# A change to a kernel

A Trainium2 kernel in raw Bass. Each change is traced through the code before it is run; then its result is given, and at the end why.

## The inputs

From the reference program:

~~~python
kernel_name = 'mk_cond_seq_d1_seqx_r2_8215a7'
~~~

The reference program's inputs, by name, type and shape:

~~~text
x: float32 [4, 1024, 512]
cond_1024: float32 [4, 512]
L0_cond_g1: float32 [1]
L0_cond_g2: float32 [1]
L0_cond_gq: float32 [1]
L0_cond_gk: float32 [1]
L0_cond_Wqkv: float32 [1536, 512]
L0_cond_bqkv: float32 [1536]
L0_cond_Wproj: float32 [512, 512]
L0_cond_bproj: float32 [512]
L0_cond_Wfc1: float32 [2048, 512]
L0_cond_bfc1: float32 [2048]
L0_cond_Wfc2: float32 [512, 2048]
L0_cond_bfc2: float32 [512]
L0_cond_Wada: float32 [3072, 512]
L0_cond_bada: float32 [3072]
~~~

## The kernel

This version passes the check below. Parts that the changes do not touch are left out, as marked.

~~~python
from contextlib import ExitStack
import concourse.bass as bass
from concourse import mybir
F32 = mybir.dt.float32
F32R = mybir.dt.float32r
ALU = mybir.AluOpType
ACT = mybir.ActivationFunctionType
P = 128
B, T, D = 4, 1024, 512
H, DH = 16, 32
FF = 4 * D
KT = D // P
HG = P // DH
NG = H // HG
CH = 512
NH = T // CH
NT = T // P
CT = CH // P
NC = B * NH
STEPS = NH * NT
BSTEPS = NG * STEPS
ADDS = NT - 1
NM = FF // P
# ... lines 24 to 28 left out
NA_NOW = 2 * D // CH
NA_LATER = 6 * D // CH - NA_NOW
SAFE = 64.0
NU = 2 * NH
SEEN = HG * CH // P
XS = 3
AFTER = B * BSTEPS
def v_of(t, steps):
    return "v", 0, t, steps
def k_of(g, half, steps):
    return "k", g, half, steps
def q_of(g, half, steps):
    return "q", g, half, steps
def placed(step, b, products):
    plan = []
    for kind, g, x, steps in products:
        plan.append((step, steps, b, kind, g, x))
        step += steps
    return plan
def first_half(v_steps, steps):
# ... lines 49 to 57 stand in the diff
PLAN += placed(27, 1, [v_of(0, 2), v_of(1, 2), k_of(0, 0, 2), q_of(0, 0, 2), k_of(1, 0, 2), v_of(2, 2), q_of(1, 0, 2), k_of(2, 0, 2),
                       q_of(2, 0, 2), v_of(3, 2), k_of(3, 0, 2), q_of(3, 0, 2), k_of(0, 1, 2), q_of(0, 1, 2), v_of(4, 2), v_of(5, 2),
                       k_of(1, 1, 3), v_of(6, 2), q_of(1, 1, 3), k_of(2, 1, 2), v_of(7, 2), q_of(2, 1, 3), k_of(3, 1, 3), q_of(3, 1, 3)])
for b in range(2, B):
    PLAN += placed(BSTEPS * b - 48, b, first_half(2, 3) + SECOND_HALF)
FILL = {step + i: (p, kind, b, g, x, i, steps) for p, (step, steps, b, kind, g, x) in enumerate(PLAN) for i in range(steps)}
UNIT = [(b, g, kind, x) for _, _, b, kind, g, x in PLAN if kind != "v"]
UNIT_END = [step + steps - 1 for step, steps, _, kind, _, _ in PLAN if kind != "v"]
VTILE = [(b, x) for _, _, b, kind, _, x in PLAN if kind == "v"]
VOUT = {step + steps: n for n, (step, steps) in enumerate((s, c) for s, c, _, kind, _, _ in PLAN if kind == "v")}
NUMBER = [sum(1 for q in PLAN[:p] if (q[3] == "v") == (PLAN[p][3] == "v")) for p in range(len(PLAN))]
ROWS, COMPACT, INVERT, INVERTED, SPREAD, OUT = 1, 2, 5, 5, 6, 8
def at_row(when):
    return {NT * (hh + 1) + when: hh for hh in range(NC * NG - 1)}
ROWS_AT, COMPACT_AT, INVERT_AT, INVERTED_AT, SPREAD_AT, OUT_AT = (at_row(x) for x in (ROWS, COMPACT, INVERT, INVERTED, SPREAD, OUT))
# ... lines 73 to 79 stand in the diff
NORM += TURN[NT:]
HOUT += [step + 1 for step in TURN[NT:]]
SPLIT = [-19, -18, -17, -16, -15, -14, -13, -12] + [step + 1 for step in HOUT[NT:]]
# ... lines 83 to 96 stand in the diff
INV_AT, FIN_AT = ({step + after: n for step, n in SUM_AT.items()} for after in (1, 2))
STACK_LOAD = {}
# ... lines 99 to 105 stand in the diff
PRODUCT_OF_V = [p for p, x in enumerate(PLAN) if x[3] == "v"]
# ... lines 107 to 117 stand in the diff
    return max(units) + 1, VTILE.index((b, t)) + 1
def full(ap):
    return ap.bitcast(F32)
def build_setup(nc, sem, small, dram, mem, psum):
    wada, wstage, wq_hi, wq_lo = mem["wada"], mem["wstage"], mem["wq_hi"], mem["wq_lo"]
    cT, ce, cs, gains, tmp, bada, ada_row = (mem[x] for x in ("cT", "c_exp", "c_sigmoid", "gains", "tmp", "bada_cols", "ada_row"))
    mod, scale1, aux = mem["mod"], mem["scale1"], psum["aux"]
# ... lines 125 to 129 left out
    wada_in = [sem(f"wada_in{n}") for n in range(NA_NOW)]
# ... lines 131 to 135 left out
    def sync(sp, load_x):
        def load_gain(n):
            g = ("g1", "g2", "gq", "gk")[n]
            sp.dma_start(gains[:, n:n + 1], dram[g].rearrange("(a n) -> a n", a=1).broadcast_to([P, 1])).then_inc(gain_in[n], 16)
        def load_wada(n):
# ... lines 141 to 151 stand in the diff
    def gpsimd(pool):
        ident, bones = small["ident"], small["head_ones"]
        pool.memset(ident[:], 0.0).then_inc(zeroed, 1)
        pool.memset(bones[:], 0.0).then_inc(zeroed, 1)
        pool.memset(small["ones"][:], 1.0).then_inc(masks, 1)
        pool.memset(small["minus_half"][:], -0.5).then_inc(masks, 1)
        pool.memset(small["ln_bias"][:], LN_BIAS).then_inc(masks, 1)
        pool.memset(small["ln_floor"][:], LN_FLOOR).then_inc(masks, 1)
# ... lines 160 to 187 left out
    def tensor_row(pe, n):
        pe.wait_ge(silu_c, 1)
        pe.wait_ge(wada_in[n], 16)
        for k in range(KT):
            mm = nc.tensor.matmul(row_bank[n][0:B, :], silu[:, k, :], wada[:, n, k, :], start=(k == 0), stop=(k == KT - 1))
        mm.then_inc(row_mm, 1)
    def tensor_turn(pe):
        pe.wait_ge(row_moved, NA_NOW)
        for j in range(2 * KT):
            mm = nc.tensor.transpose(aux[:, j * B:(j + 1) * B], ada_row[0:B, j * P:(j + 1) * P], small["ident"][0:B, 0:B])
# ... lines 198 to 207 left out
        nc.vector.tensor_scalar(small["x_gain"][:], gains[:, 0:1], float(D) ** 0.5, None, ALU.mult).then_inc(gain_chain, 1)
# ... lines 209 to 238 left out
def build_attention(nc, sem, small, dram, mem, psum, mlp):
    h_hi, h_lo, v, k_stack, q_stack, probs, sums = (mem[x] for x in ("h_hi", "h_lo", "v", "k_stack", "q_stack", "probs", "sums"))
    raw, squares, norms, parts, inverse, compact, o_out = (mem[x] for x in ("raw", "squares", "norms", "parts", "inverse", "compact", "o_out"))
    xt, unused, h_full, v_bias, qk_bias, mod, scale1 = (mem[x] for x in ("xt", "unused", "h_full", "v_bias", "qk_bias", "mod", "scale1"))
    x_sq, x_sqc, x_inv, wq_hi, wq_lo = (mem[x] for x in ("x_sq", "x_sqc", "x_inv", "wq_hi", "wq_lo"))
# ... lines 244 to 250 left out
    x_in = [sem(f"x_in{s}") for s in range(XS)]
    stat, stat_clamped, inv_done, x_normed = sem("stat"), sem("stat_clamped"), sem("inv_done"), sem("x_normed")
    turned, h_moved, hi_done, lo_done = sem("turned"), sem("h_moved"), sem("hi_done"), sem("lo_done")
# ... lines 254 to 256 left out
    normed, part_hi, part_lo, parts_stored = sem("normed"), sem("part_hi"), sem("part_lo"), sem("parts_stored")
    k_in = [[sem(f"k_in{s}_{h}") for h in range(NH)] for s in range(2)]
    q_in = [sem(f"q_in{h}") for h in range(NH)]
    qk_mm, exp_done, pv_mm = sem("qk_mm"), sem("exp_done"), sem("pv_mm")
    added = sem("added")
    rs_mm, rows_moved, o_done, o_stored = sem("rs_mm"), sem("rows_moved"), sem("o_done"), sem("o_stored")
    rows_stored, compact_in, inverted = sem("rows_stored"), sem("compact_in"), sem("inverted")
    inverse_stored, inverse_in = sem("inverse_stored"), sem("inverse_in")
    ada_w_in = [sem(f"ada_w_in{i}") for i in range(NA_LATER)]
    ada_bias_in, ada_mm, ada_made, ada_stored = sem("ada_bias_in"), sem("ada_mm_later"), sem("ada_made"), sem("ada_stored_later")
# ... lines 267 to 273 stand in the diff
        return (h_moved if n % 2 == 0 else h_moved_too), n // 2 + 1
    def bank_of_product(p):
        return pv[0] if p < FIRST_PRODUCTS and p % 2 == 1 else gemm
# ... lines 277 to 296 stand in the diff
                dst, got = q_stack[half], q_in[half]
                if group >= 1:
                    sp.wait_ge(qk_mm, 2 * (STEPS * (group - 1) + NT * (half + 1)))
            for a in range(2):
                for c in range(2):
                    r = slice((2 * a + c) * DH, (2 * a + c + 1) * DH)
                    part = a if which == "k" else c
                    sp.dma_start(full(dst[r]), src[part]).then_inc(got, 16)
        def store_o(hh):
            sp.wait_ge(o_done, hh + 1)
            g = hh // NH % NG
            sp.dma_start(dram["heads_out"][hh // (NG * NH) * NH + hh % NH, g * P:(g + 1) * P, :], o_out[:]).then_inc(o_stored, 16)
        def store_rows(hh):
            sp.wait_ge(rows_moved, hh + 1)
            sp.dma_start(dram["rows"], inverse[0:P:DH, :]).then_inc(rows_stored, 16)
# ... lines 312 to 317 left out
        def spread_inverse(hh):
            sp.wait_ge(inverse_stored, 16 * (hh + 1))
            for h in range(HG):
                sp.dma_start(inverse[h * DH:(h + 1) * DH, :], dram["inverse"][h:h + 1, :].broadcast_to([DH, CH])).then_inc(inverse_in, 16)
        setup["sync"](sp, load_x)
        sp.dma_start(v_bias[:], dram["bqkv"][2 * D:3 * D].rearrange("(a n) -> a n", a=1).broadcast_to([P, D])).then_inc(const_in, 16)
        sp.dma_start(qk_bias[:], dram["bqkT"]).then_inc(const_in, 16)
        for L in range(START, AFTER + 1):
# ... lines 326 to 332 left out
                spread_inverse(SPREAD_AT[L])
            if L in XLOAD_AT:
# ... lines 335 to 344 stand in the diff
                    for h in range(NH):
                        sp.dma_start(dram["ada_c"].rearrange("(b h) n -> b h n", h=NH)[:, h, i * CH:(i + 1) * CH], o_out[r, :]).then_inc(ada_stored, 16)
            mlp_step(L)
        last = NC * NG - 1
# ... lines 349 to 354 left out
    def tensor(pe):
        mlp_last = mlp["tensor"](pe)
        issued = dict(squares=0, turns=0, rows=0)
        def qk(L, p):
            group, st = L // STEPS, L % STEPS
            half, j = st // NT, st % NT
# ... lines 361 to 371 left out
            for i in range(2):
                h = 2 * p + i
                mm = nc.tensor.matmul(scores[p][:, i, :], k_stack[s][:, h, j * P:(j + 1) * P], q_stack[half][:, h, :],
                                      start=True, stop=True)
            mm.then_inc(qk_mm, 1)
        def weigh(l):
# ... lines 378 to 386 left out
            for h in range(HG):
                mm = nc.tensor.matmul(pv[hh % NH][h * DH:(h + 1) * DH, :], v[b % 2][:, j, (g * HG + h) * DH:(g * HG + h + 1) * DH],
# ... lines 389 to 397 left out
        def row_sums(hh):
            pe.wait_ge(added, ADDS * (hh + 1))
            aux_free()
            for h in range(HG):
                mm = nc.tensor.matmul(aux[h * DH:(h + 1) * DH, :], small["ones"][:], sums[:, h, :], start=True, stop=True)
            mm.then_inc(rs_mm, 1)
            issued["rows"] += 1
        def sum_squares(n):
            pe.wait_ge(sq_done, n + 1)
            aux_free()
            nc.tensor.matmul(aux[:], small["head_ones"][:], squares[:], start=True, stop=True).then_inc(ss_mm, 1)
            issued["squares"] += 1
        def turn(n):
            pe.wait_ge(x_normed, n + 1)
            if n >= NT:
                aux_free()
            elif n >= CT:
# ... lines 415 to 421 stand in the diff
            earlier = p - 2 if p < FIRST_PRODUCTS else p - 1
            if p == FIRST_PRODUCTS:
                earlier = p - 1 if (p - 1) % 2 == 0 else p - 2
            if earlier >= 0:
                pe.wait_ge(v_moved if PLAN[earlier][3] == "v" else raw_done, NUMBER[earlier] + 1)
        def unit_products(p, which, b, g, half, lo, hi):
            at = (0 if which == "q" else D) + g * P
            c = slice(half * CH, (half + 1) * CH)
            terms = [(w, h, k) for k in range(KT) for w, h in ((wq_hi, h_hi), (wq_hi, h_lo), (wq_lo, h_hi))]
            if lo == 0:
                bank_free(p)
                pe.wait_ge(lo_done, b * NT + (half + 1) * CT)
                pe.wait_ge(setup["low"], 2 if which == "k" else 3)
            for n in range(lo, hi):
                w, h, k = terms[n]
                mm = nc.tensor.matmul(bank_of_product(p)[:], w[:, k, at:at + P], h[:, k, c], start=(n == 0), stop=(n == len(terms) - 1))
            if hi == len(terms):
                mm.then_inc(unit_mm, 1)
        def v_products(p, b, t, lo, hi):
# ... lines 441 to 446 left out
            for n in range(lo, hi):
                h, w, k = terms[n]
                mm = nc.tensor.matmul(bank_of_product(p)[:], h[:, k, c], w[:, k, 2 * D:3 * D], start=(n == 0), stop=(n == len(terms) - 1))
            if hi == len(terms):
                mm.then_inc(v_mm, 1)
        def fill(L, part):
            if L not in FILL:
                return
            p, kind, b, g, x, i, steps = FILL[L]
# ... lines 456 to 463 left out
        for L in range(START, AFTER):
# ... lines 465 to 490 left out
            if L == ADA_MM:
                for k in range(KT):
                    for i, r in enumerate(ada_rows):
                        if k == 0:
                            pe.wait_ge(ada_w_in[i], 16)
                        mm = nc.tensor.matmul(pv[1][r, :], silu[:, k, :], ada_w[i][:, k, :], start=(k == 0), stop=(k == KT - 1))
# ... lines 497 to 499 left out
    def scalar(act):
        mlp_step, mlp_last = mlp["scalar"](act)
        def logarithm(n):
# ... lines 503 to 505 left out
            nc.scalar.activation(norms[:], aux[:], ACT.Ln, scale=LN_SCALE, bias=small["ln_floor"][:]).then_inc(ln_done, 1)
        def inverse_root(n):
            act.wait_ge(ln_done, n + 1)
            nc.scalar.activation(norms[:], norms[:], ACT.Exp, scale=-0.5, bias=small["ln_bias"][:]).then_inc(norm_done, 1)
# ... lines 510 to 512 left out
                act.wait_ge(ss_mm, n)
            nc.scalar.activation(squares[:], raw[n % 2][:], ACT.Square).then_inc(sq_done, 1)
        def first_h_out(n):
# ... lines 516 to 523 stand in the diff
        def split_h(n):
            t = n % NT
            act.wait_ge(*moved(n))
# ... lines 527 to 531 left out
        def exponentials(L, p):
# ... lines 533 to 536 left out
            act.wait_ge(qk_mm, 2 * L + p + 1)
            nc.scalar.activation(probs[L % RING][:, 2 * p:2 * p + 2, :], scores[p][:], ACT.Exp,
                                 bias=small["shift"][:]).then_inc(exp_done, 1)
        def move_rows(hh):
# ... lines 541 to 543 left out
            else:
                act.wait_ge(ada_made, NA_LATER)
            nc.scalar.activation(inverse[:], aux[:], ACT.Copy).then_inc(rows_moved, 1)
        setup["scalar_first"](act)
        for L in range(START, AFTER):
            if L in ROW_MOVED:
                setup["scalar_row"](act, ROW_MOVED[L])
# ... lines 551 to 554 left out
            if L in SPLIT_W["act"]:
                setup["scalar_split"](act, SPLIT_W["act"][L])
            if L == ADA_LOAD:
# ... lines 558 to 563 stand in the diff
                act.wait_ge(ada_mm, 1)
            if L in INV_AT:
                logarithm(INV_AT[L])
# ... lines 567 to 590 left out
        for L in range(START, AFTER):
# ... lines 592 to 597 left out
    def vector(dve):
        mlp_step, mlp_last = mlp["vector"](dve)
        def add(l):
# ... lines 601 to 623 left out
        def raw_out(n):
            b, g, which, half = UNIT[n]
# ... lines 626 to 629 left out
            if n >= 2:
                dve.wait_ge(part_lo, n - 1)
            nc.vector.tensor_scalar(raw[n % 2][:], bank_of_product(PRODUCT_OF_UNIT[n])[:], qk_bias[:, col:col + 1], None, ALU.add).then_inc(raw_done, 1)
        def v_out(n):
# ... lines 634 to 636 left out
                dve.wait_ge(const_in, 32)
            if b >= 2:
                dve.wait_ge(pv_mm, BSTEPS * (b - 1))
# ... lines 640 to 656 stand in the diff
            bank = bank_of_turn(n)
# ... lines 658 to 665 stand in the diff
            mv.then_inc(h_moved, 1)
        def make_parts(n):
            r = raw[n % 2]
            dve.wait_ge(norm_done, n + 1)
# ... lines 670 to 683 stand in the diff
                raw_out(RAW_AT[L])
            if L in VOUT:
                v_out(VOUT[L])
# ... lines 687 to 694 left out
            if L > 0:
                add(L - 1)
            if L in FIN_AT and not parts_first:
# ... lines 698 to 704 stand in the diff
            if L in SPLIT_W["dve"]:
                setup["vector_split"](dve, SPLIT_W["dve"][L])
            if L == MOD_MADE:
                setup["vector_mod"](dve)
            if L == ADA_MADE:
                dve.wait_ge(ada_mm, 1)
                dve.wait_ge(ada_bias_in, 16 * NA_LATER)
                dve.wait_ge(lo_done, NT)
                for r in ada_rows:
                    nc.vector.tensor_tensor(o_out[r, :], pv[1][r, :], inverse[r, :], ALU.add).then_inc(ada_made, 1)
# ... lines 715 to 720 left out
def build_mlp(nc, sem, small, dram, mem, psum):
# ... lines 722 to 724 left out
    y, y_next, result, gate1, gate2 = (mem[x] for x in ("y", "y_next", "result", "gate1", "gate2"))
    p_bias, f2_bias, f1_bias, gated_bias = (mem[x] for x in ("p_bias", "f2_bias", "f1_bias", "gated_bias"))
    mod, scale1, y_sq, y_sqc, y_inv = (mem[x] for x in ("mod_mlp", "scale1_mlp", "y_sq", "y_sqc", "y_inv"))
    heads_first = [y[:, t, :].rearrange("p (k n) -> p k n", k=KT) for t in range(CT)]
# ... lines 729 to 733 left out
    part_lo, parts_stored, qk_mm, pv_mm, rs_mm = (sem(x) for x in ("part_lo", "parts_stored", "qk_mm", "pv_mm", "rs_mm"))
    o_done, o_stored, ada_stored, rows_moved, raw_done = (sem(x) for x in ("o_done", "o_stored", "ada_stored_later", "rows_moved", "raw_done"))
    f1_in, f2_in, p_bias_in = sem("f1_bias_in"), sem("f2_bias_in"), sem("p_bias_in")
    proj_bias_gated, x_biased, z_moved_too = sem("proj_bias_gated"), sem("x_biased"), sem("z_moved_too")
# ... lines 738 to 744 stand in the diff
    y_taken = sem("y_taken")
    y_gated, y_done, y_stat, y_clamped, y_inverse = sem("y_gated"), sem("y_done"), sem("y_stat"), sem("y_clamped"), sem("y_inverse")
    mod_ready, y_normed, turned, z_moved, z_hi, z_lo = (sem(x) for x in ("mod_ready_mlp", "y_normed", "turned_mlp", "z_moved", "z_hi_done", "z_lo_done"))
    up_mm, gelu_done, act_hi, act_lo = sem("up_mm"), sem("gelu_done"), sem("act_hi"), sem("act_lo")
    down_mm, acc_mm, acc_moved, out_done = (sem(x) for x in ("down_mm", "acc_mm", "acc_moved", "out_done"))
    bias_gated, y_biased = sem("bias_gated"), sem("y_biased")
    out_stored = [sem(f"out_stored{s}") for s in range(2)]
    SPLIT = {2 + 3 * t: t for t in range(CT)}
# ... lines 753 to 759 stand in the diff
        if isinstance(c, int) and c == 0:
            return acc[t] if k < KT // 2 else (up + acc)[t]
# ... lines 762 to 766 left out
    def chunks(prepare, turn_tile, mlp, finish, fori):
# ... lines 768 to 783 left out
    def sync(sp):
        def load_heads(c, t, tile, signal):
            sp.dma_start(tile, dram["heads_out"][c, :, t * P:(t + 1) * P].rearrange("(k p) n -> p k n", p=P)).then_inc(signal, 16)
        def load_x(c, t, tile, signal):
            sp.dma_start(tile, dram["x"].rearrange("b (h n) d -> (b h) n d", h=NH)[c, t * P:(t + 1) * P, :]).then_inc(signal, 16)
        def load_gate(c):
            sp.dma_start(gate1[:], dram["ada_c"][bass.ts(c, 1), 0:D].broadcast_to([P, D])).then_inc(gate1_in, 16)
        def load_mod(c):
            sp.dma_start(mod[:], dram["ada_c"][c, D:3 * D].rearrange("(j p) -> p j", p=P),
                         allow_slow_non_contiguous=True).then_inc(mod_in, 16)
        def step(L):
            if L == MOD_LOAD:
# ... lines 796 to 814 stand in the diff
            chunks(prepare, nothing, mlp, finish, sp.Fori)
            for s in range(2):
                sp.wait_ge(out_stored[s], 16 * NC * CT // 2)
        def prepare(c, m):
            if m == 0:
                sp.wait_ge(y_done, CT * c)
                load_gate(c)
# ... lines 822 to 839 left out
    def scalar(act):
        def load_w1(i):
            r = slice(i * LOADED, (i + 1) * LOADED)
            act.dma_start(w1_raw[:, r, :, :], dram["wfc1R"][:, r, :, :]).then_inc(w1_in[i], 16)
        def load_w2(i):
            r = slice(i * LOADED, (i + 1) * LOADED)
            act.dma_start(w2_raw[:, r, :], dram["wfc2R"][:, r, :]).then_inc(w2_in[i], 16)
# ... lines 847 to 849 left out
        def high2(m):
            act.wait_ge(w2_in[m // LOADED], 16)
            nc.scalar.activation(w2[0][:, m, :], w2_raw[:, m, :], ACT.Copy).then_inc(w2_high, 1)
        def step(L):
            if L == WP_LOAD:
                act.wait_ge(pv_mm, (B - 1) * BSTEPS)
# ... lines 856 to 860 left out
            if L in HEADS_HIGH:
                t = HEADS_HIGH[L]
                act.wait_ge(heads_first_in, 16 * CT)
                nc.scalar.activation(z[0][:, :, t * P:(t + 1) * P], heads_first[t], ACT.Copy).then_inc(heads_hi, 1)
# ... lines 865 to 881 stand in the diff
            high1(2)
            act.wait_ge(pv_mm, AFTER)
            square(2)
            turn_tile(0, 0)
            square(3)
            turn_tile(0, 1)
            act.preload_act_table(ACT.Gelu_apprx_tanh)
            turn_tile(0, 2)
# ... lines 890 to 899 left out
        def turn_tile(c, t):
            act.wait_ge(up_mm, NM * c)
            if isinstance(c, int) and c == 0:
                act.wait_ge(turned, t + 1)
                act.wait_ge(mod_ready, 1)
                if t >= 2:
                    act.wait_ge(z_lo, t - 1)
                for k in range(KT // 2, KT):
                    mv = nc.scalar.activation(z_full[t % 2][:, k, :], turn_bank(c, t, k)[:, k * P:(k + 1) * P], ACT.Identity,
                                              scale=scale1[:, k:k + 1], bias=mod[:, k:k + 1])
                mv.then_inc(z_moved_too, 1)
                act.wait_ge(z_moved_too, t + 1)
            act.wait_ge(z_moved, CT * c + t + 1)
            nc.scalar.activation(z[0][:, :, t * P:(t + 1) * P], z_full[t % 2][:], ACT.Copy).then_inc(z_hi, 1)
        def mlp(c, m):
# ... lines 915 to 918 left out
            else:
                act.wait_ge(act_lo, NM * c)
            nc.scalar.activation(act_full[m % 2][:], up[m % 2], ACT.Gelu_apprx_tanh, bias=f1_bias[:, m:m + 1]).then_inc(gelu_done, 1)
            if isinstance(c, int) and c == 0:
                if m + AHEAD1 < NM:
                    high1(m + AHEAD1)
                if m + AHEAD2 < NM:
                    high2(m + AHEAD2)
            act.wait_ge(gelu_done, n + 1)
            if m >= 2:
                act.wait_ge(down_mm, (NM - 1) * c + m - 1)
            else:
                act.wait_ge(acc_mm, CT * c)
            nc.scalar.activation(act_parts[m % 2][:, 0, :], act_full[m % 2][:], ACT.Copy).then_inc(act_hi, 1)
# ... lines 933 to 938 stand in the diff
                pool.wait_ge(heads_hi, t + 1)
                nc.gpsimd.tensor_tensor(z[1][:, :, r], heads_first[t], full(z[0][:, :, r]), ALU.subtract).then_inc(heads_lo, 1)
            if L in X_BIASED:
# ... lines 942 to 948 stand in the diff
                nc.gpsimd.tensor_tensor(y_next[:, t, :], y_next[:, t, :], gated, ALU.add).then_inc(x_biased, 1)
# ... lines 950 to 959 stand in the diff
            nc.gpsimd.tensor_tensor(y_inv[:, t:t + 1], y_sqc[:, t:t + 1], small["minus_half"][:, 0:1], ALU.pow).then_inc(y_inverse, 1)
        def prepare(c, m):
            if m == NORM:
                pool.wait_ge(y_clamped, norms_before(c) + 1)
                nc.gpsimd.tensor_tensor(y_inv[:], y_sqc[:], small["minus_half"][:, 0:CT], ALU.pow).then_inc(y_inverse, 1)
        def turn_tile(c, t):
            r = slice(t * P, (t + 1) * P)
            pool.wait_ge(z_hi, CT * c + t + 1)
# ... lines 968 to 973 stand in the diff
                t = m - BIAS - 1
                pool.wait_ge(bias_gated, c + 1)
                pool.wait_ge(y_taken, c + 1)
                nc.gpsimd.tensor_tensor(y[:, t, :], y[:, t, :], gated_bias[:], ALU.add).then_inc(y_biased, 1)
            pool.wait_ge(act_hi, NM * c + m + 1)
            nc.gpsimd.tensor_tensor(act_parts[m % 2][:, 1, :], act_full[m % 2][:], full(act_parts[m % 2][:, 0, :]), ALU.subtract).then_inc(act_lo, 1)
        return step, last
    def tensor(pe):
        pairs = ((0, 0), (0, 1), (1, 0))
        def first_projection(t):
# ... lines 984 to 987 left out
            for k in range(KT):
                for i, (a, b) in enumerate(pairs):
                    mm = nc.tensor.matmul(acc[t], z[b][:, k, r], wp[a][:, k, :], start=(k == 0 and i == 0), stop=(k == KT - 1 and i == 2))
# ... lines 991 to 1004 left out
        def prepare(c, m):
            if m in PROJ:
# ... lines 1007 to 1011 left out
                for k in range(KT):
                    for i, (a, b) in enumerate(pairs):
                        mm = nc.tensor.matmul(proj, heads_parts[:, b, k, :], wp[a][:, k, :],
                                              start=(k == 0 and i == 0), stop=(k == KT - 1 and i == 2))
                mm.then_inc(proj_mm, 1)
        def turn_tile(c, t):
            pe.wait_ge(y_normed, CT * c + t + 1)
            if not (isinstance(c, int) and c == 0):
                pe.wait_ge(z_moved, CT * c + t)
            elif t == 0:
                pe.wait_ge(raw_done, len(UNIT))
            elif t == 1:
                pe.wait_ge(o_done, NC * NG - 1)
            if isinstance(c, int) and c == 1 and t == 0:
                pe.wait_ge(rows_moved, NC * NG)
            for k in range(KT):
                mm = nc.tensor.transpose(turn_bank(c, t, k)[:, k * P:(k + 1) * P], y_norm[t % 2][:, k * P:(k + 1) * P], small["ident"][:])
            mm.then_inc(turned, 1)
# ... lines 1030 to 1043 left out
        def lift(c, m):
# ... lines 1045 to 1049 left out
            for k in range(KT):
                for i, (a, b) in enumerate(pairs):
                    mm = nc.tensor.matmul(up[m % 2], w1[a][:, m, k, :], z[b][:, k, :],
# ... lines 1053 to 1076 left out
    def vector(dve):
        def low1(m):
            dve.wait_ge(w1_high, m + 1)
            nc.vector.tensor_tensor(w1[1][:, m, :, :], w1_raw[:, m, :, :], full(w1[0][:, m, :, :]), ALU.subtract).then_inc(w1_low, 1)
        def low2(m):
            dve.wait_ge(w2_high, m + 1)
            nc.vector.tensor_tensor(w2[1][:, m, :], w2_raw[:, m, :], full(w2[0][:, m, :]), ALU.subtract).then_inc(w2_low, 1)
        def step(L):
            if L in WP_LOW:
                k = WP_LOW[L]
                dve.wait_ge(wp_high, k + 1)
                nc.vector.tensor_tensor(wp[1][:, k, :], wp_raw[:, k, :], full(wp[0][:, k, :]), ALU.subtract).then_inc(wp_low, 1)
            if L == SCALE:
                dve.wait_ge(mod_in, 16)
                nc.vector.tensor_scalar(scale1[:], mod[:, KT:2 * KT], 1.0, None, ALU.add).then_inc(mod_ready, 1)
        def make_y(c, t):
            n = CT * c + t
            yt = y_next[:, t, :]
            dve.wait_ge(proj_mm, n + 1)
# ... lines 1096 to 1102 stand in the diff
            dve.wait_ge(x_in, 16 * (n + 1 - CT))
            nc.vector.tensor_tensor(yt, yt, x_tile[:], ALU.add).then_inc(y_done, 1)
            square(c, t)
        def square(c, t):
            n = CT * c + t
            yt = y_next[:, t, :]
# ... lines 1109 to 1112 left out
            nc.vector.tensor_tensor_reduce(y_norm[t % 2][:], yt, yt, 1.0, 0.0, ALU.mult, ALU.add, y_sq[:, t:t + 1]).then_inc(y_stat, 1)
# ... lines 1114 to 1142 left out
        def turn_tile(c, t):
            n = CT * c + t
            if t == 0:
                dve.wait_ge(y_inverse, norms_before(c) + 1)
                dve.wait_ge(mod_ready, c + 1)
                normalise(c, 0)
                normalise(c, 1)
            dve.wait_ge(turned, n + 1)
            if t + 2 < CT:
                normalise(c, t + 2)
            move_z(c, t, KT)
# ... lines 1154 to 1180 left out
        def first_z_low(t):
            r = slice(t * P, (t + 1) * P)
            dve.wait_ge(z_hi, t + 1)
            nc.vector.tensor_tensor(z[1][:, :, r], z_full[t % 2][:], full(z[0][:, :, r]), ALU.subtract).then_inc(z_lo, 1)
        def last(invert, output):
# ... lines 1186 to 1189 left out
            dve.wait_ge(pv_mm, AFTER - 1)
# ... lines 1191 to 1195 left out
            dve.wait_ge(rs_mm, NC * NG)
            first_y(2)
            first_norm(1)
            first_clamp(2)
# ... lines 1200 to 1207 stand in the diff
            first_z_low(2)
            first_z_low(3)
            low1(2)
# ... lines 1211 to 1231 left out
def place(nc):
    first = -(-nc.sbuf_base // 32) * 32
    mem = {}
    def put(name, offset, shape, dt=F32):
        mem[name] = nc.alloc_sbuf_tensor_at(name, [P] + shape, dt, offset=offset)
    def put_all(name, offset, count, shape, dt=F32, step=None):
        size = 4
        for n in shape:
            size *= n
        mem[name] = [nc.alloc_sbuf_tensor_at(f"{name}{i}", [P] + shape, dt, offset=offset + i * (step or size)) for i in range(count)]
    K = 1024
# ... lines 1243 to 1253 left out
    put("unused", b + 20 * K, [D])
    put("v_bias", b + 22 * K, [D])
    put_all("k_stack", c, 2, [HG, T], F32R)
    put_all("q_stack", c + 32 * K, NH, [HG, CH], F32R)
    mem["v"] = [nc.alloc_sbuf_tensor_at(f"v{i}", [P, NT, D], F32, offset=at) for i, at in enumerate((a + 80 * K, c + 48 * K))]
    put_all("probs", c + 64 * K, RING, [HG, CH])
    put("sums", c + 88 * K, [HG, CH])
    put("inverse", c + 96 * K, [CH])
# ... lines 1262 to 1267 stand in the diff
    put_all("z", a + 64 * K, 2, [KT, CH], F32R)
    put_all("wp", a + 80 * K, 2, [KT, D], F32R)
    put("w1_raw", a + 32 * K, [NM, KT, P])
    put("wp_raw", a + 88 * K, [KT, D])
    put("y", b, [CT, D])
    put("y_next", b + 8 * K, [CT, D])
    put_all("result", b + 16 * K, 2, [D])
# ... lines 1275 to 1298 left out
def program(nc, x, cT, wadaT, bada, badaT, wqkvT, bqkv, bqkT, wprojT, bproj, wfc1R, bfc1T, wfc2R, bfc2, g1, g2, gq, gk, out):
    dram = dict(x=x, cT=cT, wadaT=wadaT, bada=bada, badaT=badaT, wqkvT=wqkvT, bqkv=bqkv, bqkT=bqkT, wprojT=wprojT, bproj=bproj,
                wfc1R=wfc1R, bfc1T=bfc1T, wfc2R=wfc2R, bfc2=bfc2, g1=g1, g2=g2, gq=gq, gk=gk, out=out)
    dram["ada_c"] = nc.dram_tensor("ada_c", [NC, NA_LATER * CH], F32, kind="Internal").ap()
    dram["parts"] = nc.dram_tensor("parts_scratch", [B * NG * NU, 2, P, CH], F32, kind="Internal").ap()
    dram["rows"] = nc.dram_tensor("rows_scratch", [HG, CH], F32, kind="Internal").ap()
    dram["inverse"] = nc.dram_tensor("inverse_scratch", [HG, CH], F32, kind="Internal").ap()
    dram["heads_out"] = nc.dram_tensor("heads_out", [NC, D, CH], F32, kind="Internal").ap()
    with ExitStack() as ctx:
        small = {}
        for name, cols in (("ident", P), ("head_ones", P), ("ones", DH), ("minus_half", CT), ("ln_bias", 1), ("ln_floor", 1), ("shift", 1),
                           ("silu", KT * B), ("x_gain", 1), ("y_gain", 1), ("s_gain", 1)):
            small[name] = ctx.enter_context(nc.sbuf_tensor(name, [P, cols], F32))
        mem = place(nc)
        psum = dict(scores=[ctx.enter_context(nc.psum_tensor(f"scores{p}", [P, 2, CH], F32)) for p in range(2)],
                    pv=[ctx.enter_context(nc.psum_tensor(f"pv{h}", [P, CH], F32)) for h in range(NH)],
                    gemm=ctx.enter_context(nc.psum_tensor("gemm", [P, CH], F32)),
                    aux=ctx.enter_context(nc.psum_tensor("aux", [P, CH], F32)))
        signals = {}
        def sem(name):
            if name not in signals:
                signals[name] = ctx.enter_context(nc.semaphore(name))
            return signals[name]
# ... lines 1322 to 1364 left out
~~~

## The check

Each version is built for the chip and then run in the instruction-level simulator with its race detector on. The run must end, and the outputs must be finite and agree with the reference within bounds. A version can fail by a data race, a semaphore race, a deadlock, NaN or inf, wrong values, a read of memory that it has not written, or a refusal by the build. The simulator fills memory that was never written with NaN and refuses most reads of bytes that still belong to an earlier tile.

## Change 1, to the kernel above

~~~diff
--- before.py
+++ after.py
@@ -49,9 +49,9 @@
     return [p for g in range(NG) for p in (k_of(g, 0, steps), q_of(g, 0, steps), v_of(g, v_steps))]
 SECOND_HALF = [k_of(0, 1, 3), q_of(0, 1, 3), v_of(4, 2), v_of(5, 2), k_of(1, 1, 3), v_of(6, 2), q_of(1, 1, 3),
                k_of(2, 1, 3), v_of(7, 2), q_of(2, 1, 3), k_of(3, 1, 3), q_of(3, 1, 3)]
-START, AFTER_LAST = -24, 2
-PLAN = placed(-18, 0, [v_of(0, 1), v_of(1, 1), v_of(2, 1), v_of(3, 1), k_of(0, 0, 1), q_of(0, 0, 1), v_of(4, 1), v_of(5, 1)])
-PLAN += placed(-9, 0, [k_of(0, 1, 1), q_of(0, 1, 1)])
+START, AFTER_LAST = -25, 2
+PLAN = placed(-18, 0, [v_of(0, 1), v_of(1, 1), v_of(2, 1), k_of(0, 0, 1), q_of(0, 0, 1), v_of(3, 1), v_of(4, 1), v_of(5, 1),
+                       k_of(0, 1, 1), q_of(0, 1, 1)])
 FIRST_PRODUCTS = len(PLAN)
 PLAN += placed(0, 0, [v_of(6, 1), v_of(7, 2), k_of(1, 0, 2), q_of(1, 0, 2), k_of(1, 1, 2), k_of(2, 0, 2), q_of(2, 0, 2),
                       q_of(1, 1, 2), k_of(3, 0, 2), q_of(3, 0, 2), k_of(2, 1, 2), q_of(2, 1, 2), k_of(3, 1, 2), q_of(3, 1, 2)])
@@ -73,7 +73,7 @@
 STAT = [-24, -23, -22, -21, -20, -19, -18, -17]
 NORM = [-23, -22, -21, -20, -19, -18, -17, -16]
 TURN = [-24, -23, -22, -21, -19, -18, -17, -16] + [19, 21, 23, 27, 31, 35, 39, 45]
-HOUT = [-19, -19, -17, -17, -15, -15, -13, -13]
+HOUT = [-19, -19, -18, -18, -17, -16, -15, -15]
 for b in range(2, B):
     TURN += [BSTEPS * b - 78 + 8 * t for t in range(NT)]
 STAT += [step - 1 for step in TURN[NT:]]
@@ -83,14 +83,15 @@
 STAT_AT, NORM_AT, TURN_AT, SPLIT_AT = ({step: n for n, step in enumerate(table)} for table in (STAT, NORM, TURN, SPLIT))
 HOUT_ACT = {step: n for n, step in enumerate(HOUT) if n < NT and n % 2 == 1}
 HOUT_AT = {step: n for n, step in enumerate(HOUT) if n not in HOUT_ACT.values()}
-XLOAD_AT = {step + 1: n + XS for n, step in enumerate(TURN) if n + XS < B * NT}
-SPLIT_W = {"act": {-21: 0, -18: 1, -16: 2}, "dve": {-19: 0, -17: 1, -15: 2}}
-ROW_MM, ROW_MOVED, MOD_TURN, MOD_MADE, GAINS = {-24: 0, -23: 1}, {-23: 0, -22: 1}, -22, -20, -21
-ADA_LOAD, ADA_MM, ADA_MADE, ADA_STORED = -17, -10, -9, -8
+XLOAD_AT = {step + 1: n + XS for n, step in enumerate(TURN) if NT <= n < B * NT - XS}
+XLOAD_AT.update({NT + n: NT + n for n in range(XS)})
+SPLIT_W = {"act": {-23: 0, -20: 1, -17: 2}, "dve": {-20: 0, -19: 1, -16: 2}}
+ROW_MM, ROW_MOVED, MOD_TURN, MOD_MADE, GAINS = {-25: 0, -24: 1}, {-24: 0, -22: 1}, -23, -20, -18
+ADA_LOAD, ADA_BIAS, ADA_MM, ADA_MADE, ADA_STORED = -14, -9, -8, -5, 2
 RAW_AT = {step + 1: n for n, step in enumerate(UNIT_END)}
 SUM_AT = {}
 for n, step in enumerate(UNIT_END):
-    step += 2
+    step += 1 if step < 0 else 2
     while step in SUM_AT or step in ROWS_AT or step in TURN_AT and step >= 0:
         step += 1
     SUM_AT[step] = n
@@ -99,7 +100,7 @@
 for step, n in FIN_AT.items():
     b, g, kind, half = UNIT[n]
     first = STEPS * (NG * b + g - 1)
-    at = first + NT * (half + 1) + (-1 if kind == "k" else 3)
+    at = first + NT * (half + 1) + (-1 if kind == "k" else 3) if step >= 0 else step + 3
     STACK_LOAD.setdefault(max(step + 1, at), []).append(n)
 TAIL = max(FIN_AT) + 1
 PRODUCT_OF_UNIT = [p for p, x in enumerate(PLAN) if x[3] != "v"]
@@ -107,11 +108,10 @@
 LOADED = 4
 WP_LOAD, WP_HIGH, WP_LOW = 194, {200 + 2 * k: k for k in range(KT)}, {201 + 2 * k: k for k in range(KT)}
 PAIRED = max(FILL)
-HEADS_LOAD, X_LOAD = {TAIL + 7: (0, 1), TAIL + 15: (2, 3)}, {TAIL + 23: (0, 1), TAIL + 31: (2, 3)}
+HEADS_LOAD, BIAS_LOAD, X_LOAD = {TAIL + 2 + 3 * t: t for t in range(CT)}, TAIL + 14, {TAIL + 17 + 3 * t: t for t in range(CT)}
 HEADS_HIGH, HEADS_LOW, X_BIASED = ({TAIL + after + 2 * t: t for t in range(CT)} for after in (18, 19, 34))
-MOD_LOAD, SCALE = 2, 10
-W1_LOAD = {TAIL + 11: 0, TAIL + 27: 1}
-W2_LOAD = {TAIL + 33: 0}
+MOD_LOAD, SCALE = 8, 14
+W1_LOAD = {AFTER - 3: 0}
 def used_before(n):
     b, t = n // NT - 1, n % NT
     units = [i for i, (ub, _, _, half) in enumerate(UNIT) if ub == b and half == t // CT]
@@ -141,11 +141,11 @@
             sp.dma_start(wada[:, n, :, :], dram["wadaT"][:, n * CH:(n + 1) * CH].rearrange("(k p) n -> p k n", p=P)).then_inc(wada_in[n], 16)
         sp.dma_start(cT[:], dram["cT"].rearrange("(k p) b -> p k b", p=P)).then_inc(c_in, 16)
         load_wada(0)
+        load_wada(1)
         load_x(0)
         load_gain(0)
-        load_wada(1)
-        load_x(1)
-        load_x(2)
+        for n in range(1, NT):
+            load_x(n)
         sp.dma_start(bada[:], dram["badaT"]).then_inc(bias_in, 16)
         for n in range(1, 4):
             load_gain(n)
@@ -267,7 +267,23 @@
     def bank_of_turn(n):
         return scores[n % CT // 2][:, n % 2, :] if n < NT else aux
     def buffer_of_turn(n):
-        return h_full if n >= NT or n % 2 == 0 else o_out[:].rearrange("p (k n) -> p k n", k=KT)
+        if n >= NT or n % 4 == 0:
+            return h_full
+        if n % 4 == 3:
+            return mem["h_spare"]
+        return (None, o_out, inverse)[n % 4][:].rearrange("p (k n) -> p k n", k=KT)
+    def x_of(n):
+        return xt[n % XS] if n < XS or n >= NT else mem["x_ahead"][n - XS]
+    x_ahead_in = [sem(f"x_ahead_in{n}") for n in range(NT)]
+    def x_landed(n):
+        if n < NT:
+            return x_ahead_in[n], 16
+        return x_in[n % XS], 16 * sum(1 for m in range(NT, n + 1) if m % XS == n % XS)
+    def parts_of(n):
+        return mem["parts_ahead"][n // 2] if n < 4 and n % 2 == 1 else parts
+    parts_first_stored = [sem(f"parts_first_stored{n}") for n in range(4)]
+    def stored(n):
+        return (parts_first_stored[n], 16) if n < 4 else (parts_stored, 16 * (n - 3))
     def moved(n):
         if n >= NT:
             return h_moved, n - NT // 2 + 1
@@ -277,20 +293,23 @@
     def sync(sp):
         mlp_step, mlp_last = mlp["sync"](sp)
         def load_x(n):
-            if n >= XS:
+            if n >= NT:
                 sp.wait_ge(turned, n - XS + 1)
             b, t = n // NT, n % NT
-            sp.dma_start(xt[n % XS][:], dram["x"][b, t * P:(t + 1) * P, :]).then_inc(x_in[n % XS], 16)
+            sp.dma_start(x_of(n)[:], dram["x"][b, t * P:(t + 1) * P, :]).then_inc(x_landed(n)[0], 16)
         def store_parts(n):
             sp.wait_ge(part_lo, n + 1)
-            sp.dma_start(dram["parts"][n].rearrange("c p n -> p c n"), full(parts[:])).then_inc(parts_stored, 16)
+            sp.dma_start(dram["parts"][n].rearrange("c p n -> p c n"), full(parts_of(n)[:])).then_inc(stored(n)[0], 16)
         def load_stack(n):
             b, g, which, half = UNIT[n]
             group = b * NG + g
-            sp.wait_ge(parts_stored, 16 * (n + 1))
+            sp.wait_ge(*stored(n))
             src = dram["parts"][n].rearrange("c (h d) n -> c d h n", h=HG)
             if which == "k":
                 dst, got = k_stack[g % 2][:, :, half * CH:(half + 1) * CH], k_in[g % 2][half]
+                if group == 0:
+                    sp.wait_ge(turned, NT)
+                    sp.wait_ge(lo_done, NT)
                 if group >= 2:
                     sp.wait_ge(qk_mm, 2 * STEPS * (group - 1))
             else:
@@ -335,10 +354,14 @@
                 load_x(XLOAD_AT[L])
             if L in OUT_AT:
                 store_o(OUT_AT[L])
+            if L < 0:
+                for n in STACK_LOAD.get(L, ()):
+                    load_stack(n)
             if L in FIN_AT:
                 store_parts(FIN_AT[L])
-            for n in STACK_LOAD.get(L, ()):
-                load_stack(n)
+            if L >= 0:
+                for n in STACK_LOAD.get(L, ()):
+                    load_stack(n)
             if L == ADA_STORED:
                 sp.wait_ge(ada_made, NA_LATER)
                 for i, r in enumerate(ada_rows):
@@ -415,7 +438,7 @@
                 pe.wait_ge(h_moved if n % 2 == 0 else h_moved_too, (n - CT) // 2 + 1)
             bank = bank_of_turn(n)
             for k in range(KT):
-                mm = nc.tensor.transpose(bank[:, k * P:(k + 1) * P], xt[n % XS][:, k * P:(k + 1) * P], small["ident"][:])
+                mm = nc.tensor.transpose(bank[:, k * P:(k + 1) * P], x_of(n)[:, k * P:(k + 1) * P], small["ident"][:])
             mm.then_inc(turned, 1)
             issued["turns"] += 1
         def bank_free(p):
@@ -516,8 +539,8 @@
             bank, h = bank_of_turn(n), buffer_of_turn(n)
             act.wait_ge(turned, n + 1)
             act.wait_ge(setup["mod_ready"], B + 1)
-            if n >= 2:
-                act.wait_ge(lo_done, n - 1)
+            if n >= CT:
+                act.wait_ge(lo_done, n - CT + 1)
             for k in range(KT):
                 mv = nc.scalar.activation(h[:, k, :], bank[:, k * P:(k + 1) * P], ACT.Identity, scale=scale1[:, k:k + 1], bias=mod[:, 0, k:k + 1])
             mv.then_inc(h_moved_too, 1)
@@ -558,6 +581,10 @@
                 for i in range(NA_LATER):
                     cols = slice((NA_NOW + i) * CH, (NA_NOW + i + 1) * CH)
                     act.dma_start(ada_w[i], dram["wadaT"][:, cols].rearrange("(k p) n -> p k n", p=P)).then_inc(ada_w_in[i], 16)
+            if L == ADA_BIAS:
+                act.wait_ge(lo_done, NT - 1)
+                for i in range(NA_LATER):
+                    cols = slice((NA_NOW + i) * CH, (NA_NOW + i + 1) * CH)
                     act.dma_start(inverse[ada_rows[i], :], dram["bada"][cols].rearrange("(a n) -> a n", a=1).broadcast_to([B, CH])).then_inc(ada_bias_in, 16)
             if L == 0:
                 setup["scalar_ready"](act)
@@ -640,17 +667,17 @@
             nc.vector.tensor_tensor(v[b % 2][:, t, :], bank_of_product(PRODUCT_OF_V[n])[:], v_bias[:], ALU.add).then_inc(v_moved, 1)
         def statistics(n):
             t = n % NT
-            dve.wait_ge(x_in[n % XS], 16 * (n // XS + 1))
+            dve.wait_ge(*x_landed(n))
             if n > 0:
                 dve.wait_ge(stat_clamped, n)
-            nc.vector.tensor_tensor_reduce(unused[:], xt[n % XS][:], xt[n % XS][:], 1.0, 0.0, ALU.mult, ALU.add,
+            nc.vector.tensor_tensor_reduce(unused[:], x_of(n)[:], x_of(n)[:], 1.0, 0.0, ALU.mult, ALU.add,
                                            x_sq[:, t:t + 1]).then_inc(stat, 1)
             dve.wait_ge(stat, n + 1)
             nc.vector.tensor_scalar(x_sqc[:, t:t + 1], x_sq[:, t:t + 1], EPS2, None, ALU.max).then_inc(stat_clamped, 1)
         def normalise(n):
             t = n % NT
             dve.wait_ge(inv_done, n + 1)
-            nc.vector.tensor_scalar(xt[n % XS][:], xt[n % XS][:], x_inv[:, t:t + 1], small["x_gain"][:],
+            nc.vector.tensor_scalar(x_of(n)[:], x_of(n)[:], x_inv[:, t:t + 1], small["x_gain"][:],
                                     ALU.mult, ALU.mult).then_inc(x_normed, 1)
         def h_out(n):
             b = n // NT
@@ -658,8 +685,8 @@
             dve.wait_ge(turned, n + 1)
             if n >= NT:
                 dve.wait_ge(lo_done, n)
-            elif n >= 2:
-                dve.wait_ge(lo_done, n - 1)
+            elif n >= CT:
+                dve.wait_ge(lo_done, n - CT + 1)
             for k in range(KT):
                 mv = nc.vector.tensor_scalar(buffer_of_turn(n)[:, k, :], bank[:, k * P:(k + 1) * P], scale1[:, b * KT + k:b * KT + k + 1],
                                              mod[:, b, k:k + 1], ALU.mult, ALU.add)
@@ -670,14 +697,17 @@
             nc.vector.scalar_tensor_tensor(r[:], norms[:], 1.0 / EPS2 ** 0.5, r[:], ALU.min, ALU.mult).then_inc(normed, 1)
             dve.wait_ge(normed, n + 1)
             if n > 0:
-                dve.wait_ge(parts_stored, 16 * n)
+                if n < 4 and n % 2 == 0 or n == 4:
+                    dve.wait_ge(*stored(n - 2))
+                elif n > 4:
+                    dve.wait_ge(*stored(n - 1))
             gain = small["s_gain"][:] if UNIT[n][2] == "q" else 1.0
-            nc.vector.tensor_scalar(parts[:, 0, :], r[:], gain, None, ALU.mult).then_inc(part_hi, 1)
+            nc.vector.tensor_scalar(parts_of(n)[:, 0, :], r[:], gain, None, ALU.mult).then_inc(part_hi, 1)
             dve.wait_ge(part_hi, n + 1)
-            nc.vector.scalar_tensor_tensor(parts[:, 1, :], r[:], gain, full(parts[:, 0, :]), ALU.mult, ALU.subtract).then_inc(part_lo, 1)
+            nc.vector.scalar_tensor_tensor(parts_of(n)[:, 1, :], r[:], gain, full(parts_of(n)[:, 0, :]), ALU.mult, ALU.subtract).then_inc(part_lo, 1)
         setup["vector_first"](dve)
         for L in range(START, AFTER):
-            parts_first = L in FIN_AT and L in RAW_AT and RAW_AT[L] == FIN_AT[L] + 2
+            parts_first = L in FIN_AT and (L < 0 or L in RAW_AT and RAW_AT[L] == FIN_AT[L] + 2)
             if parts_first:
                 make_parts(FIN_AT[L])
             if L in RAW_AT:
@@ -698,7 +728,7 @@
                 make_parts(FIN_AT[L])
             if L in STAT_AT:
                 statistics(STAT_AT[L])
-            if L == START:
+            if L == STAT[0]:
                 setup["vector_x_gain"](dve)
             if L == GAINS:
                 setup["vector_gains"](dve)
@@ -738,7 +768,7 @@
     wp_in = sem("wp_in")
     w1_in, w2_in = ([sem(f"{w}_in{i}") for i in range(NM // LOADED)] for w in ("w1", "w2"))
     wp_high, wp_low, w1_high, w1_low, w2_high, w2_low = (sem(x) for x in ("wp_high", "wp_low", "w1_high", "w1_low", "w2_high", "w2_low"))
-    heads_first_in, x_first_in = sem("heads_first_in"), sem("x_first_in")
+    heads_first_in, x_first_in, gate1_first_in = sem("heads_first_in"), sem("x_first_in"), sem("gate1_first_in")
     x_in, gate1_in, gate2_in, mod_in = sem("x_in_mlp"), sem("gate1_in"), sem("gate2_in"), sem("mod_in_mlp")
     heads_hi, heads_lo, proj_mm, proj_moved = sem("heads_hi"), sem("heads_lo"), sem("proj_mm"), sem("proj_moved")
     heads_in = [sem(f"heads_in{s}") for s in range(2)]
@@ -753,7 +783,7 @@
     PROJ = {3 + 3 * t: t for t in range(CT)}
     MAKE = {4 + 3 * t: t for t in range(CT)}
     NORM = 13
-    BIAS = 2
+    BIAS = 6
     LAG = 2
     AHEAD1, AHEAD2 = 3, 2
     def turn_bank(c, t, k):
@@ -796,19 +826,6 @@
                 sp.wait_ge(ada_stored, 16 * NA_LATER * NH)
                 load_mod(0)
                 sp.dma_start(f1_bias[:], dram["bfc1T"]).then_inc(f1_in, 16)
-            if L in HEADS_LOAD:
-                sp.wait_ge(part_lo, len(UNIT))
-                sp.wait_ge(parts_stored, 16 * len(UNIT))
-                sp.wait_ge(o_stored, 16 * NG * NH)
-                for t in HEADS_LOAD[L]:
-                    load_heads(0, t, heads_first[t], heads_first_in)
-                if L == min(HEADS_LOAD):
-                    load_gate(0)
-                else:
-                    sp.dma_start(p_bias[:], dram["bproj"].rearrange("(a n) -> a n", a=1).broadcast_to([P, D])).then_inc(p_bias_in, 16)
-            if L in X_LOAD:
-                for t in X_LOAD[L]:
-                    load_x(0, t, y_next[:, t, :], x_first_in)
         def last():
             sp.wait_ge(o_stored, 16 * NC * NG)
             sp.dma_start(f2_bias[:], dram["bfc2"].rearrange("(a n) -> a n", a=1).broadcast_to([P, D])).then_inc(f2_in, 16)
@@ -865,17 +882,14 @@
             if L in W1_LOAD:
                 act.wait_ge(part_lo, len(UNIT))
                 load_w1(W1_LOAD[L])
-            if L in W2_LOAD:
-                act.wait_ge(qk_mm, 2 * STEPS * (NC * NG // NH - 1))
-                load_w2(W2_LOAD[L])
         def last(move_rows):
             act.wait_ge(qk_mm, 2 * AFTER)
             high1(0)
             high1(1)
-            for i in range(1, NM // LOADED):
+            for i in range(NM // LOADED):
                 load_w2(i)
-                if i >= len(W1_LOAD):
-                    load_w1(i)
+                if i + 1 < NM // LOADED:
+                    load_w1(i + 1)
             move_rows()
             square(0)
             square(1)
@@ -933,6 +947,20 @@
         return step, last
     def gpsimd(pool):
         def step(L):
+            if L in HEADS_LOAD:
+                t = HEADS_LOAD[L]
+                if t == 0:
+                    pool.wait_ge(part_lo, len(UNIT))
+                    pool.wait_ge(parts_stored, 16 * (len(UNIT) - 4))
+                    pool.wait_ge(o_stored, 16 * NG * NH)
+                src = dram["heads_out"][0, :, t * P:(t + 1) * P].rearrange("(k p) n -> p k n", p=P)
+                pool.dma_start(heads_first[t], src).then_inc(heads_first_in, 16)
+            if L == BIAS_LOAD:
+                pool.dma_start(p_bias[:], dram["bproj"].rearrange("(a n) -> a n", a=1).broadcast_to([P, D])).then_inc(p_bias_in, 16)
+                pool.dma_start(gate1[:], dram["ada_c"][0:1, 0:D].broadcast_to([P, D])).then_inc(gate1_first_in, 16)
+            if L in X_LOAD:
+                t = X_LOAD[L]
+                pool.dma_start(y_next[:, t, :], dram["x"][0, t * P:(t + 1) * P, :]).then_inc(x_first_in, 16)
             if L in HEADS_LOW:
                 t = HEADS_LOW[L]
                 r = slice(t * P, (t + 1) * P)
@@ -942,7 +970,7 @@
                 t = X_BIASED[L]
                 if t == 0:
                     pool.wait_ge(p_bias_in, 16)
-                    pool.wait_ge(gate1_in, 16)
+                    pool.wait_ge(gate1_first_in, 16)
                     nc.gpsimd.tensor_tensor(gated, gate1[:], p_bias[:], ALU.mult).then_inc(proj_bias_gated, 1)
                     pool.wait_ge(proj_bias_gated, 1)
                     pool.wait_ge(x_first_in, 16 * CT)
@@ -950,10 +978,7 @@
         def last():
             for t in range(CT - 1):
                 inverse_root(t)
-            turn_tile(0, 0)
             inverse_root(CT - 1)
-            turn_tile(0, 1)
-            pool.wait_ge(f2_in, 16)
             chunks(prepare, turn_tile, mlp, nothing, pool.Fori)
         def inverse_root(t):
             pool.wait_ge(y_clamped, t + 1)
@@ -968,6 +993,8 @@
             nc.gpsimd.tensor_tensor(z[1][:, :, r], z_full[t % 2][:], full(z[0][:, :, r]), ALU.subtract).then_inc(z_lo, 1)
         def mlp(c, m):
             if m == BIAS:
+                if isinstance(c, int) and c == 0:
+                    pool.wait_ge(f2_in, 16)
                 pool.wait_ge(gate2_in, 16 * (c + 1))
                 nc.gpsimd.tensor_tensor(gated_bias[:], gate2[:], f2_bias[:], ALU.mult).then_inc(bias_gated, 1)
             if BIAS < m <= BIAS + CT:
@@ -1096,7 +1123,7 @@
             dve.wait_ge(y_taken, c)
             nc.vector.tensor_tensor(yt, proj, p_bias[:], ALU.add).then_inc(proj_moved, 1)
             if t == 0:
-                dve.wait_ge(gate1_in, 16 * (c + 1))
+                dve.wait_ge(gate1_in, 16 * c)
             dve.wait_ge(proj_moved, n + 1)
             nc.vector.tensor_tensor(yt, yt, gate1[:], ALU.mult).then_inc(y_gated, 1)
             dve.wait_ge(y_gated, n + 1 - CT)
@@ -1200,8 +1227,10 @@
             first_z(0)
             first_y(3)
             first_norm(2)
+            first_z_low(0)
             first_z(1)
             first_clamp(3)
+            first_z_low(1)
             first_norm(3)
             first_z(2)
             first_z(3)
@@ -1262,6 +1291,9 @@
     put("o_out", c + 98 * K, [CH])
     put("wada", c + 32 * K, [NA_NOW, KT, CH])
     put("ada_row", c, [NA_NOW * CH])
+    put_all("x_ahead", c + 4 * K, NT - XS, [D])
+    put("h_spare", c + 14 * K, [KT, P])
+    put_all("parts_ahead", c + 56 * K, 2, [2, CH], F32R)
     mem["wstage"] = [nc.alloc_sbuf_tensor_at(f"wstage{i}", [P, KT, D], F32, offset=at)
                      for i, at in enumerate((c + 16 * K, c + 24 * K, c + 48 * K))]
     put_all("w1", a, 2, [NM, KT, P], F32R)
~~~

### Trace

**Step 1, hunks in order.**
- START goes from -24 to -25, and the first ten products are packed at -18..-9.
- HOUT, XLOAD_AT, SPLIT_W, the row and mod steps and the ADA steps are retimed. SUM_AT and STACK_LOAD get new values at negative steps.
- HEADS_LOAD, BIAS_LOAD and X_LOAD are respaced, W1_LOAD shrinks and W2_LOAD goes.
- Setup issues all eight x loads.
- New helpers are `x_of`, `x_landed`, `parts_of`, `stored` and a four-buffer `buffer_of_turn`. They bring 13 semaphores: eight `x_ahead_in`, four `parts_first_stored`, one `gate1_first_in`.
- Stack loads of group 0 get waits, and at negative steps they come before the stores.
- The bias load is split off to ADA_BIAS.
- DVE waits in `h_out` and `make_parts` change.
- Heads, x, p_bias and first gate loads move from SP to Pool.
- BIAS goes from 2 to 6, and `f2_in` is awaited at m == 6.
- Two z-low subtractions move from Pool to DVE.
- New memory is `x_ahead`, `h_spare` and `parts_ahead`.

**Step 2, memory.** `ada_row` takes c..c+4K. `x_ahead` is 5 x 2K, so c+4K..c+14K. `h_spare` takes c+14K..c+16K, and `wstage0` starts at c+16K. `parts_ahead` is 2 x 4K, so c+56K..c+64K, behind `wstage2` (c+48K..c+56K) and below `probs` (c+64K). They alias only `k_stack[0]` (c..c+16K) and `v[1]` tiles 4..7 among the printed placements. Lines 1243-1253 are left out and cannot be checked.

**Step 3, k_stack[0] against x_ahead and h_spare.** Can `load_stack(0)` overwrite live data? It waits `turned` >= 8, so all PE reads of x are over, and `lo_done` >= 8, so `h_spare` (n = 3, 7) has been read. The `ada_row` transposes feed `mod_ready`, which precedes every h. Those two waits close it.

**Step 4, v[1] against parts_ahead.** Stores 1 and 3 read `parts_ahead`. SP awaits `stored(1)` and `stored(3)` before issuing the q loads. PE needs `q_in`, and the exponentials and adds follow. Batch 1 v tiles are written from step 29 on, after adds that depend on both halves' q. The DMA reads are therefore ordered ahead.

**Step 5, parts reuse.** Units 0 and 2 use `parts`; 1 and 3 have their own buffers. Unit 2 waits `stored(0)` and unit 4 waits `stored(2)`. Unit 5 waits `parts_stored` 16, which is unit 4, because `16 * (n - 3)` at n = 4 is 16. The total is 16 * (64 - 4), as Pool's wait says. Each early DMA has its own semaphore, so no count is met by another.

**Step 6, schedule of the first units.** UNIT_END is -15, -14, -10, -9. RAW and SUM are both -14, -13, -9, -8. INV is -13, -12, -8, -7, FIN is -12, -11, -7, -6, and the stack loads are -9, -8, -4, -3. Can the shared RAW and SUM step lock? PE's sum at -14 needs `sq_done` 1, from raw of the product issued at -15, so PE has already issued it. `raw_out(2)` at -9 needs `part_lo` 1, made at -12. On DVE `make_parts` goes first for L < 0. SP stores unit 0 at -12 and loads it at -9. No cycle shows. The order inside ACT's step is partly left out.

**Step 7, product banks.** Products 0..9 alternate gemm and pv[0], and each waits for p - 2. For p = 10, p - 1 = 9 is odd, so `earlier` is 8, the last gemm user. q01 is still p = 9, in pv[0], as in the old plan; weigh's own waits are left out.

**Step 8, h tiles.** Buffers by n % 4 are h_full, o_out, inverse, h_spare. n = 4 on DVE at -17 waits `lo_done` 1, whose split is at -19. n = 5 on ACT at -16 waits 2 (split -18). n = 7 at -15 waits 4 (split -16, earlier on ACT). Turns 4..7 wait for moves 0..3 at steps -19, -19, -18, -18, all available. Products find their tiles: v0 at -18 follows split -19, k00 at -15 needs four (split -16), k01 at -10 needs eight (split -12). Weights: low 1, 2, 3 come at -20, -19, -16, in time for -18, -15, -14.

**Step 9, inverse and o_out for ada.** Does the bias DMA hit h tile 6 in `inverse`? ACT waits `lo_done, NT - 1` = 7, which includes tile 6. DVE writes `o_out` only after `lo_done` 8 and `ada_bias_in` 64. Store at 2 precedes MOD_LOAD at 8, which waits for it. `move_rows` waits `ada_made`. That is sound.

**Step 10, x loads after the first batch.** XLOAD gives 8, 9, 10 at steps 8, 9, 10, into xt[2], xt[0], xt[1], waiting `turned` 6, 7, 8. n = 11 at 20 waits `turned` 9. `x_landed(8)` is 16 on x_in[2] and n = 11 is 32, with nothing earlier incrementing them. The last is n = 28, which loads 31. Each tile is loaded once.

**Step 11, Pool's loads.** `gate1` reads `ada_c` in DRAM, and Pool has no wait on `ada_stored`. Pool waits `o_stored` 128 at TAIL+2, however; SP issued those stores only after its own `ada_stored` wait at step 8. The order is transitive through a full completion count. The x view is right: chunk 0 is b = 0, rows 0..511. Four heads and four x DMAs meet 16 * CT. The DMAs neither cast nor touch PSUM, and plain copies are legal from Pool. What p_bias and gate1 alias is left out.

**Step 12, gate1 counts.** Only chunks 1.. now increment `gate1_in`, and `make_y` waits 16 * c, so chunk 1 waits for 16. The first load has its own semaphore, awaited before Pool's multiply. `first_y` is left out; had it waited on `gate1_in` it would hang, and nothing printed shows such a wait.

**Step 13, z-low on DVE.** `first_z_low(0)` waits `z_hi` 1. ACT reaches it after square(2) and needs `z_moved` 1, from first_z(0), already issued. `first_z_low(1)` needs ACT's turn_tile(0, 1), behind square(3), which needs first_y(3), also earlier on DVE. Its `z_moved` 2 comes from first_z(1), issued before. Pool's inverse_root(3) waits for first_clamp(3) and no longer for z. ACT's turn_tile(0, 2) gets `z_lo` 1. The increments still total four, with Pool's two calls removed.

**Step 14, weights and BIAS.** w1 chunk 0 loads at 253; `last` loads w2 0..3 and w1 1..3, each once, after `qk_mm` 512. high1(0) and high1(1) need chunk 0 only. BIAS 6 biases y at m = 7..10, within 16, and `f2_in` is awaited before f2_bias is read.

**Step 15, weighing.** No fault was found in the printed lines. The riskiest new access is the k stack load of group 0 over `x_ahead` and `h_spare`, closed by `sp.wait_ge(turned, NT)` with `sp.wait_ge(lo_done, NT)`. The remaining risk is in left-out placements and waits, with a race the likeliest way to fail. The forecast is a pass.

Verdict before the run: it passes the check (chance of passing: 77 in 100).

### Result

The version passed the check. It also gave the right result on a Trainium2 chip.

## Why change 1 passed

A near version failed with a semaphore race:

~~~text
SemaphoreRace: SP (I-167) waits for semaphore $101 parts_stored >= 16, which can be met by SP (I-162) (incremented it to 16) and also by SP (I-164) (incremented it to 32): on hardware the wait may pass after either.
~~~

From that version to this one (the hunks that bear on the fault; 4 others are left out):

~~~diff
--- before.py
+++ after.py
@@ -282,4 +282,7 @@
     def parts_of(n):
         return mem["parts_ahead"][n // 2] if n < 4 and n % 2 == 1 else parts
+    parts_first_stored = [sem(f"parts_first_stored{n}") for n in range(4)]
+    def stored(n):
+        return (parts_first_stored[n], 16) if n < 4 else (parts_stored, 16 * (n - 3))
     def moved(n):
         if n >= NT:
@@ -297,9 +300,9 @@
         def store_parts(n):
             sp.wait_ge(part_lo, n + 1)
-            sp.dma_start(dram["parts"][n].rearrange("c p n -> p c n"), full(parts_of(n)[:])).then_inc(parts_stored, 16)
+            sp.dma_start(dram["parts"][n].rearrange("c p n -> p c n"), full(parts_of(n)[:])).then_inc(stored(n)[0], 16)
         def load_stack(n):
             b, g, which, half = UNIT[n]
             group = b * NG + g
-            sp.wait_ge(parts_stored, 16 * (n + 1))
+            sp.wait_ge(*stored(n))
             src = dram["parts"][n].rearrange("c (h d) n -> c d h n", h=HG)
             if which == "k":
@@ -696,7 +699,7 @@
             if n > 0:
                 if n < 4 and n % 2 == 0 or n == 4:
-                    dve.wait_ge(parts_stored, 16 * (n - 1))
+                    dve.wait_ge(*stored(n - 2))
                 elif n > 4:
-                    dve.wait_ge(parts_stored, 16 * n)
+                    dve.wait_ge(*stored(n - 1))
             gain = small["s_gain"][:] if UNIT[n][2] == "q" else 1.0
             nc.vector.tensor_scalar(parts_of(n)[:, 0, :], r[:], gain, None, ALU.mult).then_inc(part_hi, 1)
@@ -949,5 +952,5 @@
                 if t == 0:
                     pool.wait_ge(part_lo, len(UNIT))
-                    pool.wait_ge(parts_stored, 16 * len(UNIT))
+                    pool.wait_ge(parts_stored, 16 * (len(UNIT) - 4))
                     pool.wait_ge(o_stored, 16 * NG * NH)
                 src = dram["heads_out"][0, :, t * P:(t + 1) * P].rearrange("(k p) n -> p k n", p=P)
~~~

The easiest break is the scratch round trip of the first units. Stores 0 and 1 now come from different buffers (`parts` and `parts_ahead[0]`), so `make_parts(1)` no longer waits for store 0. Both stores are issued, at steps -12 and -11, before `load_stack(0)` at -9.

The near version counted both on `parts_stored`. Its message says that SP's wait for 16 can be met by I-162 and also by I-164. These are likely stores 0 and 1, and I-167 the wait of `load_stack(0)`, which could then read unit 0's scratch before it has landed.

Here `(parts_first_stored[n], 16) if n < 4` gives each early store its own count. From unit 4 on `parts_stored` is shared, but unit 5 waits for 16, and each later unit for all earlier counts, before it fills `parts`. So at most one of those stores is in flight. Pool's total is 16 * 60 to match.

The earlier passing kernel was protected by `dve.wait_ge(parts_stored, 16 * n)` before every unit after the first. The rule comes from the message and also from the DMA page: one semaphore per in-flight slot, since another DMA's partial increments can fill the count. `gate1_first_in` also separates Pool's load from SP's; no message shows a fault there.

The trace in hindsight. The forecast was right. Step 5 decided it: units 1 and 3 have their own buffers, each of the four early stores its own semaphore, and unit 5 waits for unit 4's 16 on `parts_stored`. The near version already had the separate buffers; the four separate semaphores are what it lacked.

Step 15 ranked the load over `x_ahead` and `h_spare` as the riskiest access, while the near version broke at the store counts that step 5 had closed. Steps 2, 7, 11, 12 and 13 leaned on left-out lines: placements, `weigh`, the aliases of `p_bias` and `gate1`, `first_y`, and the body of `square`. The check and the chip run met no fault there.

To carry over. When extra buffers let a second DMA start before the first has landed, look for every wait on a partial count of their shared semaphore. Where a wait counts only some of the stores in flight together on one semaphore, give the stores that it counts a semaphore of their own, or wait for the earlier store before the next is issued; later totals must drop the increments moved away.
